# A change to a kernel

A Trainium2 kernel in raw Bass. Each change is traced through the code before it is run; then its result is given, and at the end why.

## The inputs

The reference program's inputs, by name, type and shape:

~~~text
x: float32 [1, 1024, 128]
ctx_768: float32 [1, 6404, 96]
L0_xattn_Wq: float32 [128, 128]
L0_xattn_bq: float32 [128]
L0_xattn_Wk: float32 [96, 128]
L0_xattn_bk: float32 [128]
L0_xattn_Wv: float32 [96, 128]
L0_xattn_bv: float32 [128]
L0_ffn_Wg: float32 [8, 128]
L0_ffn_ln_scale: float32 [8, 128]
L0_ffn_ln_bias: float32 [8, 128]
L0_ffn_W1: float32 [8, 128, 32]
L0_ffn_b1: float32 [8, 32]
L0_ffn_W2: float32 [8, 32, 128]
L0_ffn_b2: float32 [8, 128]
L1_xattn_Wq: float32 [128, 512]
L1_xattn_Wk: float32 [96, 512]
L1_xattn_Wv: float32 [96, 512]
L1_xattn_Wo: float32 [512, 128]
L1_xattn_bo: float32 [128]
L1_ffn_gw: float32 [128, 32]
L1_ffn_gb: float32 [32]
L1_ffn_w1: float32 [32, 128, 64]
L1_ffn_b1: float32 [32, 64]
L1_ffn_w3: float32 [32, 128, 64]
L1_ffn_b3: float32 [32, 64]
L1_ffn_w2: float32 [32, 64, 128]
L1_ffn_b2: float32 [32, 128]
L1_ffn_sw1: float32 [128, 128]
L1_ffn_sb1: float32 [128]
L1_ffn_sw3: float32 [128, 128]
L1_ffn_sb3: float32 [128]
L1_ffn_sw2: float32 [128, 128]
L1_ffn_sb2: float32 [128]
~~~

## The kernel

This version passes the check below. Parts that the changes do not touch are left out, as marked.

~~~python
from contextlib import ExitStack
import concourse.bass as bass
from concourse import mybir
F32 = mybir.dt.float32
F32R = mybir.dt.float32r
BF16 = mybir.dt.bfloat16
U32 = mybir.dt.uint32
ALU = mybir.AluOpType
ACT = mybir.ActivationFunctionType
AX = mybir.AxisListType.X
P = 128
TOK = 1024
TT = TOK // P
HALF = TOK // 2
D = 128
KEYS = 6404
CD = 96
KT = 126
TILES = 51
CH = 3
CHUNKS = TILES // CH
ONES_AT, CLO_FIRST = TILES // 2, 2 * CH
CK = CH * KT
PADDED = TILES * KT
PAD_AT = KEYS - (TILES - 1) * KT
HEADS = 8
HD = 64
E0, H0 = 8, 32
EG0 = P // H0
G0 = E0 // EG0
E1, H1 = 32, 64
G1 = E1 * H1 // P
GROUPS, TOPK = 8, 4
EPS = 1e-5
PAD_SCORE = -1e30
PAIR_W = 3 * P + 2
MARK, UNUSED = 9.0, -9.0
BANKS_S = 5
B_KEYS = 2
PAIRS = ((3, 4), (5, 6))
B_MAX = 3
B_AUX, B_ACC = 5, 7
B_SHIFT = 1
B_QUERIES, QUERIES_AT = 1, 5
B_SUMS = (1, 1, 1, 1, 1, 1, 5, 0)
BATCH, BATCH_AT = 4, 7
LAST_OUT = ((3, 4), (1, 7))
FIRST_PAIRS, FIRST_KP = ((0, 1), (2, 3), (6, 7)), 4
GT = 4
GROUPS_H = -(-TILES // GT)
STEPS = TT // 2
TWO_STEPS = GROUPS_H // 2 * STEPS
FIRST_STEPS = TWO_STEPS + STEPS
KEYS_AT = (3, 6, 8, 10, 13, 15, 18, 20, 22, 24)
QUERIES_FIRST = (16, 21)
LOWEST = -3.0e38
EARLY = (3, 3, 5)
B_LOGITS, B_HIDDEN, B_SPREAD, B_MASK = 0, (1, 2, 3, 6), (5, 1, 2, 3), (7, 0)
PAIRS1 = G1 + 1
ITEMS = 2 * PAIRS1
AHEAD_UP = 12
HIDDEN1 = AHEAD_UP + 2
W_SLOTS = 4
LOADS = (0, 2, 5, 10, PAIRS1)
UP_BANKS = ((0, 2), (1, 3), (4, 5))
B_TURN, B_TURN_V, B_GATE, B_CHOICE, B_Y, B_GATING = 4, 0, 4, 4, 6, 3
RING = 16
AHEAD = RING - 1
PROBS = 2 * GT
LAST_ROWS = KEYS - (TILES - 1) * KT
def group_tiles(c):
    return min(GT, TILES - c * GT)
def rows_of(t):
    return LAST_ROWS if t == TILES - 1 else KT
def block_tiles(b):
    return range(b * GT, b * GT + group_tiles(b))
def projected_in(h, b):
    group = GROUPS_H * h + b + AHEAD
    return group if group < GROUPS_H * HEADS else None
def group_parts(g):
    n = group_tiles(g % GROUPS_H)
    return (0, slice(0, 2)), (1, slice(2, n))
def sums_kept(h):
    return min(2 * h + 2, 2 * HEADS - 3)
def queries_kept(h):
    return 2 * h - 3
def score_bank(t, half):
    return (2 * (t % GT) + half) % BANKS_S
def adds_to(h, t):
    return TILES * h + max(t, 1)
def key_bank(g):
    return FIRST_KP + g % 2 if g < EARLY[0] else FIRST_KP
def steps_in(h, b):
    group = GROUPS_H * h + b + AHEAD - 1
    if group >= GROUPS_H * HEADS:
        return [], [], []
    steps = [group * STEPS + i for i in range(STEPS)]
    middle = [GROUPS_H * STEPS + b] if h == 0 and b < STEPS else []
    return steps[:2], middle, steps[2:]
def up_set(k):
    return k % 3 if k < 9 else (k - 9) % 2
def up_before(k):
    return max((n for n in range(k) if up_set(n) == up_set(k)), default=None)
def by_vector(h, t):
    return h == HEADS - 1 or t % GT == GT - 1
def vector_done(h, t):
    before = h * (TILES // GT)
    return before + (max(t, 1) if h == HEADS - 1 else (t + 1) // GT)
def vector_adds(h, t):
    before = h * (TILES // GT)
    return before + (max(t, 1) if h == HEADS - 1 else t // GT + 1)
def build_program(nc, x, ctx_rows, ctx_t, a_wq, a_bq, a_wkt, a_bk, a_wv, a_bv,
# ... lines 113 to 116 left out
    with ExitStack() as ctx:
        def sb(name, shape, dt=F32):
            return ctx.enter_context(nc.sbuf_tensor(name, shape, dt))
        def sem(name):
            return ctx.enter_context(nc.semaphore(name))
        def sems(name, n):
            return [sem(f"{name}{i}") for i in range(n)]
        sums_dram = nc.dram_tensor("sums_scratch", [2, 2, HALF], F32, kind="Internal").ap()
        rden_dram = nc.dram_tensor("rden_scratch", [2, 2, HALF], F32, kind="Internal").ap()
        v_dram = nc.dram_tensor("v_scratch", [TILES, KT, HEADS * HD], F32, kind="Internal").ap()
        ps = ctx.enter_context(nc.psum_tensor("ps", [P, 8, HALF], F32))
# ... lines 128 to 159 left out
        in_x, in_a, in_wv, in_f0, in_c, in_f1 = (sem(f"in_{n}") for n in ("x", "a", "wv", "f0", "c", "f1"))
        in_id = sem("in_id")
        in_ctx = sems("in_ctx", CH)
        consts = sem("consts")
        ln_stats, ln_var, ln_std, ln_rstd, ln_out = (sem(f"ln_{n}") for n in ("stats", "var", "std", "rstd", "out"))
        tr_psum, tr_act, tr_dve = sem("tr_psum"), sem("tr_act"), sem("tr_dve")
        max_scored, max_reduced = sem("max_scored"), sem("max_reduced")
        slot_keys, attended = sems("slot_keys", CH), sems("attended", CH)
        scored, exped = sems("scored", 2 * CH), sems("exped", 2 * CH)
        shifted = sem("shifted")
        a_q, a_qsb, a_qhi, a_qlo, a_rows, a_chi, a_clo, a_wvs, a_qcopy, a_acczero, a_o, a_out, a_rsum, a_x = (
            sem(f"a_{n}") for n in ("q", "qsb", "qhi", "qlo", "rows", "chi", "clo", "wvs", "qcopy", "acczero",
                                    "o", "out", "rsum", "x"))
        a_plo0, a_av0 = sems("a_plo0", CH), sems("a_av0", CH)
        a_rhi = sems("a_rhi", CH)
        a_cslot, a_vproj, a_vevac, a_vout = (sems(f"a_{n}", CH) for n in ("cslot", "vproj", "vevac", "vout"))
        f_pe, f_step, f_w, f_biassb, f_gelu, f_masktsb, f_masked, f_x = (
            sem(f"f_{n}") for n in ("pe", "step", "w", "biassb", "gelu", "masktsb", "masked", "x"))
        PE_BIAS, PE_LOGITS, PE_HIDDEN, PE_MASK, PE_SPREAD, PE_OUT = 1, 2, (3, 4, 6, 7), 5, 8, 12
        ring_rows = sem("ring_rows")
        c_qproj, c_qhi, c_qlo, c_qlow, c_kp, c_khi, c_kfull = (
            sem(f"c_{n}") for n in ("qproj", "qhi", "qlo", "qlow", "kp", "khi", "kfull"))
        a_ones = sem("a_ones")
        c_klo_first, c_klo = sem("c_klo_first"), sem("c_klo")
        c_wq, c_wk, c_vload = sems("c_wq", 2), sems("c_wk", 2), sems("c_vload", 2)
        c_max, c_reduced, c_found, c_row, c_shift = (
            sem(f"c_{n}") for n in ("max", "reduced", "found", "row", "shift"))
        c_scored, c_exped, c_attended, c_sum, c_sumd = (
            sem(f"c_{n}") for n in ("scored", "exped", "attended", "sum", "sumd"))
        c_acc, c_sums, c_rden, c_out, c_x, c_bo = (sem(f"c_{n}") for n in ("acc", "sums", "rden", "out", "x", "bo"))
        c_kept, c_turn = sem("c_kept"), sem("c_turn")
        c_neg, c_over = sem("c_neg"), sem("c_over")
        a_lo, a_padd = sems("a_lo", CH), sems("a_padd", CH)
        g_step, g_logits, g_exp, g_cw, g_cwt, g_cwtsb, g_spread_ready, g_store = (
            sem(f"g_{n}") for n in ("step", "logits", "exp", "cw", "cwt", "cwtsb", "spread_ready", "store"))
# ... lines 195 to 201 left out
        def over_ctx(*shape):
            n, at = 1, used[0]
            for m in shape:
                n *= m
            used[0] += n
            flat = ctx_mem[:, at:at + n]
            return flat.rearrange("p (a b) -> p a b", a=shape[0]) if len(shape) == 2 else flat
        gl, gp, cw = over_ctx(TT, E1), over_ctx(TT, E1), over_ctx(TT, E1)
        gm, gs = over_ctx(TT), over_ctx(TT)
        pmax, pmin, qmax, qmin, keep = (over_ctx(TT, GROUPS) for _ in range(5))
        x3_t = over_ctx(TOK)
        with ExitStack() as first:
            def sb_a(name, shape, dt=F32):
                return first.enter_context(nc.sbuf_tensor(name, shape, dt))
            keys_hl = sb_a("keys_hl", [P, TILES, 2, KT], F32R)
            kslot = sb_a("kslot", [P, CH, 2, KT], F32R)
            vslot = sb_a("vslot", [KT, CH, P])
            probs0 = sb_a("probs0", [KT, CH, TOK])
            q_max = sb_a("q_max", [P, TOK], F32R)
            q_all2 = sb_a("q_all2", [P, 2, TOK], F32R)
            q_shift2 = sb_a("q_shift2", [P, 2, TOK], F32R)
            q_pad = sb_a("q_pad", [97, TOK], F32R)
            wv1_hi = sb_a("wv1_hi", [P, HEADS * HD], F32R)
            wv1_lo = sb_a("wv1_lo", [P, HEADS * HD], F32R)
            v_stage = sb_a("v_stage", [KT, CH, HALF])
            chunk_max0 = sb_a("chunk_max0", [P, TT, GROUPS_H])
            wq0 = sb_a("wq0", [P, D])
            bq0 = sb_a("bq0", [P, 1])
            wkt0 = sb_a("wkt0", [P, CD + 1])
            wv0 = sb_a("wv0", [CD + 1, D + 1])
            rsum0 = sb_a("rsum0", [P, 4, 2])
            f0w = sb_a("f0w", [P, 3 * 256 + 8 * 3 + 2 + 2 + 8 * 8])
            w2_0 = sb_a("w2_0", [P, G0, D])
            b2_0 = sb_a("b2_0", [E0, D])
            spread0 = sb_a("spread0", [E0, G0, P])
            mask0 = sb_a("mask0", [P, TT, E0])
            idx8 = sb_a("idx8", [P, TT, 8], U32)
            idxf8 = sb_a("idxf8", [P, TT, 8])
            spread0_r = sb_a("spread0_r", [E0, G0, P], F32R)
            mask_r = sb_a("mask_r", [E0, TOK], F32R)
        mask_t = mask_r[:, :].bitcast(F32)
        w1_in = f0w[:, 0:256]
# ... lines 244 to 255 left out
        with ExitStack() as second:
            def sb_b(name, shape, dt=F32):
                return second.enter_context(nc.sbuf_tensor(name, shape, dt))
# ... lines 259 to 269 left out
        with ExitStack() as third:
            def sb_c(name, shape, dt=F32):
                return third.enter_context(nc.sbuf_tensor(name, shape, dt))
# ... lines 273 to 289 left out
        def f32(ap):
            return ap.bitcast(F32)
        def halves(ap):
            return ap.rearrange("p (a b) -> p a b", a=2)
        def cols(half):
            return slice(half * HALF, (half + 1) * HALF)
        def context_lo(eng, first, end, done):
            part = slice(first, end)
            eng.wait_ge(a_chi, (end - 1) // CHUNKS + 1)
            eng.tensor_tensor(keys_hl[0:CD, part, 1, :], ctx_f.rearrange("p (n k) -> p n k", k=KT)[:, part, :],
                              f32(keys_hl[0:CD, part, 0, :]), ALU.subtract).then_inc(done, 1)
        def flat(ap):
            return ap.rearrange("p a b -> p (a b)")
        def tile_cols(t):
            return slice(t * P, (t + 1) * P)
        @block.sync
        def _(sp):
# ... lines 307 to 311 left out
            for q in range(CH):
                part = slice(q * CHUNKS * KT, (q + 1) * CHUNKS * KT)
                sp.dma_start(ctx_f[:, part], ctx_t[:, part]).then_inc(in_ctx[q], 16)
                if q == 0:
                    sp.dma_start(wv1_f, c_wv_in).then_inc(in_wv, 16)
            for dst, src in ((w1_in, f0_w1), (sc0, f0_scale), (bi0, f0_bias), (wgt, f0_wgt), (b1_0, f0_b1),
                             (w2_0[:, :, :], f0_w2), (b2_0[:, :], f0_b2), (spread0[:, :, :], spread0_in),
                             (iota[:, :], iota_in)):
                sp.dma_start(dst, src).then_inc(in_f0, 16)
            for dst, src in ((wo1[:, :, :], c_wo_in), (bo1[:, :], c_bo_in),
                             (diag[:, :], ident_in[0:TT, 0:TT])):
                sp.dma_start(dst, src).then_inc(in_c, 16)
            for h in range(2):
                sp.dma_start(wq1[:, h, :], c_wq_in[h]).then_inc(c_wq[h], 16)
                sp.dma_start(wk1[:, h, :], c_wk_in[h]).then_inc(c_wk[h], 16)
            for j in range(CH):
                sp.dma_start(vslot[:, j, 0:CD], crow_v[j]).then_inc(a_cslot[j], 16)
            with sp.Fori(0, CHUNKS) as g:
                k1 = sp.snap(g + 1)
                for j in range(CH):
                    sp.wait_ge(a_vevac[j], k1)
                    sp.dma_start(v_dram[bass.ds(g * CH + j, 1)].rearrange("a p c -> p (a c)"),
                                 v_stage[:, j, :]).then_inc(a_vout[j], 16)
            with sp.Fori(0, CHUNKS - 1) as g:
                k1 = sp.snap(g + 1)
                for j in range(CH):
                    sp.wait_ge(a_lo[j], k1)
                    sp.dma_start(vslot[:, j, 0:CD],
                                 crow_v[bass.ds(g * CH + CH + j, 1)].rearrange("a p c -> p (a c)")).then_inc(a_cslot[j], 16)
            for j in range(CH):
                sp.wait_ge(a_vout[j], 16 * CHUNKS)
            sp.wait_ge(f_x, 1)
            for h in range(2):
                sp.dma_start(v_tiles[:, h], v_dram_v[h]).then_inc(c_vload[h], 16)
            def next_weights(h):
                sp.wait_ge(c_qproj, 2 * (h - 1))
                sp.dma_start(wq1[:, h % 2, :], c_wq_in[h]).then_inc(c_wq[h % 2], 16)
                sp.wait_ge(c_kp, GROUPS_H * (h - 1))
                sp.dma_start(wk1[:, h % 2, :], c_wk_in[h]).then_inc(c_wk[h % 2], 16)
            def turn_sums(h):
                sp.wait_ge(c_kept, sums_kept(h))
                sp.dma_start(sums_dram[h % 2], spread_sums[0:P:HD, h % 2, :]).then_inc(c_turn, 16)
                sp.wait_ge(c_turn, 80 * h + 16)
                sp.dma_start(sum_cols[:, :], sums_dram[h % 2].rearrange("a (p j) -> (a p) j", j=TT)).then_inc(c_turn, 16)
                sp.wait_ge(c_rden, 2 * h + 1)
                sp.dma_start(rden_dram[h % 2].rearrange("a (p j) -> (a p) j", j=TT), rden[:, :]).then_inc(c_turn, 16)
                sp.wait_ge(c_turn, 80 * h + 48)
                for half in range(2):
                    sp.dma_start(spread_sums[half * HD:(half + 1) * HD, h % 2, :],
                                 rden_dram[h % 2, half:half + 1, :].to_broadcast([HD, HALF])).then_inc(c_turn, 16)
            next_weights(2)
            for h in range(2, HEADS + 1):
# ... lines 364 to 383 left out
        def _(pool):
# ... lines 385 to 400 left out
            pool.memset(wv0[CD:CD + 1, D:D + 1], 1.0).then_inc(a_rows, 1)
            pool.wait_ge(ln_out, TT)
            context_lo(pool, 0, CLO_FIRST, a_clo)
            pool.wait_ge(a_wvs, 1)
# ... lines 405 to 423 left out
            with pool.Fori(0, CHUNKS) as g:
                k1 = pool.snap(g + 1)
                for j in range(CH):
                    pool.wait_ge(a_rhi[j], k1)
                    pool.wait_ge(a_lo[(j - 1) % CH], k1 if j else g)
                    pool.tensor_tensor(rows_lo[:, j, :], vslot[:, j, 0:CD + 1], f32(rows_hi[:, j, :]),
                                       ALU.subtract).then_inc(a_lo[j], 1)
            pool.wait_ge(attended[CH - 1], CHUNKS)
            pool.memset(f32(q_low[0:HD, :, :]), 0.0).then_inc(ring_rows, 1)
            for g in range(AHEAD):
# ... lines 434 to 438 left out
                if g == EARLY[-1]:
                    pool.wait_ge(ln_out, 3 * TT)
                    pool.wait_ge(in_c, 48)
                    pool.tensor_tensor(x_tok[:, :, :], x_tok[:, :, :], bo1[:, :].unsqueeze(1).to_broadcast([P, TT, D]),
                                       ALU.add).then_inc(c_bo, 1)
                    pool.wait_ge(c_bo, 1)
                if g == AHEAD - 1:
                    pool.memset(f32(ring[0:HD, g:RING, :, 1, :]), 0.0).then_inc(ring_rows, 1)
                    pool.wait_ge(ring_rows, 2 * g + 2)
                    pool.memset(f32(ring[0:TT, g:RING, :, 1, :]), 1.0).then_inc(ring_rows, 1)
                else:
                    pool.memset(f32(ring[0:HD, g, :, 1, :]), 0.0).then_inc(ring_rows, 1)
                    pool.wait_ge(ring_rows, 2 * g + 2)
                    pool.memset(f32(ring[0:TT, g, :, 1, :]), 1.0).then_inc(ring_rows, 1)
                if g >= EARLY[-1]:
                    continue
                pool.wait_ge(ring_rows, 2 * g + 3)
                pool.wait_ge(c_kfull, g + 1)
                if g == 1:
                    pool.wait_ge(ln_out, 2 * TT)
                pool.tensor_tensor(ring[HD:P, g, 0:n, 1, :], k_full[:, g % 2, 0:n, :], f32(ring[HD:P, g, 0:n, 0, :]),
                                   ALU.subtract).then_inc(c_klo_first, 1)
            def normalize(h):
                pool.wait_ge(c_turn, 80 * h + 80)
                pool.wait_ge(c_acc, h + 1)
                pool.tensor_tensor(acc[:, h % BATCH, :], acc[:, h % BATCH, :], spread_sums[:, h % 2, :],
                                  ALU.mult).then_inc(c_rden, 1)
            def queries_lo(h, half):
                raw = spread_sums[half * HD:(half + 1) * HD, (h + 1) % 2, :]
                pool.wait_ge(c_kept, queries_kept(h))
                if half == 0:
                    pool.wait_ge(c_qhi, 2 * h + 2)
                    hi = q_heads[0:HD, h % 3, cols(half)]
                else:
                    pool.wait_ge(c_qlow, h + 1)
                    hi = q_low[HD:P, h % 3, cols(half)]
                pool.tensor_tensor(q_heads[HD:P, h % 3, cols(half)], raw, f32(hi), ALU.subtract).then_inc(c_qlo, 1)
            for h in range(HEADS):
# ... lines 477 to 501 left out
                if h < HEADS - 1:
                    pool.wait_ge(c_sum, adds_to(h, TILES - 1))
                    pool.wait_ge(c_sumd, vector_done(h, TILES - 1))
                    pool.tensor_tensor(sums[:, HALF:TOK], sums[:, HALF:TOK], psums_v[:, h % 2, :], ALU.add).then_inc(c_sum, 1)
            pool.wait_ge(c_attended, TILES * HEADS)
            pool.wait_ge(c_sum, adds_to(HEADS - 1, TILES - 1))
# ... lines 508 to 516 left out
        def _(act):
            def std_of(n, twice=False):
                act.wait_ge(ln_var, n + 1)
                if twice:
                    act.activation(std[:, :], mean_var[:, :, 1], ACT.Sqrt, bias=eps2_col[:, :],
                                   scale=1.0 + EPS).then_inc(ln_std, 1)
                else:
                    act.activation(std[:, :], mean_var[:, :, 1], ACT.Sqrt, bias=eps_col[:, :]).then_inc(ln_std, 1)
            def turned(n, dst):
                act.wait_ge(tr_psum, 2 * n + 1)
                act.copy(dst[:, 0:HALF], ps[:, 6, :]).then_inc(tr_act, 1)
            act.wait_ge(consts, 4)
            act.activation(first_std[:, :], zero_col[:, :], ACT.Sqrt, bias=eps_col[:, :])
            std_of(0)
            turned(0, xn_t)
            def context_hi(q):
                part = slice(q * CHUNKS, (q + 1) * CHUNKS)
                act.wait_ge(in_ctx[q], 16)
                act.copy(keys_hl[0:CD, part, 0, :],
                         ctx_f.rearrange("p (n k) -> p n k", k=KT)[:, part, :]).then_inc(a_chi, 1)
            context_hi(0)
            act.wait_ge(in_wv, 16)
            act.copy(wv1_hi[0:CD, :], wv1_f).then_inc(a_wvs, 1)
            for half in range(2):
                act.wait_ge(a_q, 3 + half)
                act.copy(q_max[0:CD + 1, cols(half)], ps[0:CD + 1, 6 + half, :]).then_inc(a_qhi, 1)
            act.copy(halves(q_raw), ps[0:CD, 6:8, :]).then_inc(a_qlo, 1)
            for n in range(TILES):
                g, j = divmod(n, CH)
                act.wait_ge(a_vproj[j], g + 1)
                if g:
                    act.wait_ge(a_vout[j], 16 * g)
                act.copy(v_stage[:, j, :], ps[0:KT, 4 + j, :]).then_inc(a_vevac[j], 1)
                if n in (1, 5):
                    context_hi(n // 4 + 1)
            act.activation(first_std[:, :], zero_col[:, :], ACT.Exp)
            def exp0(jj, kv, kp):
                act.wait_ge(a_padd[jj], kp)
                act.wait_ge(a_plo0[jj], kp)
                for half in range(2):
                    u = 2 * jj + half
                    act.wait_ge(scored[u], kv)
                    act.activation(probs0[:, jj, cols(half)], ps[0:KT, u, :], ACT.Exp, scale=float(D) ** -0.5)
            def exp0_hi(jj, kv, kp):
                for half in range(2):
                    u = 2 * jj + half
                    act.wait_ge((a_av0, attended)[half][(jj - 1) % CH], kv if jj else kp)
                    act.activation(p_hi[:, cols(half)], ps[0:KT, u, :], ACT.Exp,
                                   scale=float(D) ** -0.5).then_inc(exped[u], 1)
            def exp_tiles(k, k1, k2):
                exp0(1, k1, k)
                exp0_hi(0, k1, k)
                exp0(2, k1, k)
                exp0_hi(1, k1, k)
                if k2 is not None:
                    exp0(0, k2, k1)
                exp0_hi(2, k1, k)
            exp0(0, 1, 0)
            with act.Fori(0, CHUNKS - 1) as g:
                exp_tiles(g, act.snap(g + 1), act.snap(g + 2))
            exp_tiles(CHUNKS - 1, CHUNKS, None)
            act.wait_ge(attended[CH - 1], CHUNKS)
            act.copy(o0[:, 0:HALF], ps[0:CD + 1, 6, :]).then_inc(a_o, 1)
            def k_first(g, by_vector=False):
                n = group_tiles(g % GROUPS_H)
                act.wait_ge(c_kp, g + 1)
                act.copy(ring[:, g, 0:n, 0, :],
                         ps[:, key_bank(g), 0:n * KT].rearrange("p (n k) -> p n k", k=KT)).then_inc(c_khi, 1)
                if by_vector:
                    return
                if g >= 2:
                    act.wait_ge(c_klo_first, g - 1)
                act.copy(k_full[:, g % 2, 0:n, :],
                         ps[HD:P, key_bank(g), 0:n * KT].rearrange("p (n k) -> p n k", k=KT)).then_inc(c_kfull, 1)
            act.wait_ge(in_f0, 16 * 9)
            act.copy(spread0_r[:, :, :], spread0[:, :, :]).then_inc(f_w, 1)
            for j in range(CH):
                act.wait_ge(a_vout[j], 16 * CHUNKS)
            k_first(0)
            std_of(1, twice=True)
            for g in range(1, EARLY[0]):
                k_first(g)
            turned(1, xn_t)
            for g in range(EARLY[0], EARLY[1]):
                k_first(g)
            act.wait_ge(f_biassb, 1)
            for n in range(2 * G0):
                g, half = n // 2, n % 2
                if n == 2:
                    act.wait_ge(f_pe, PE_MASK)
                    for part in range(2):
                        ins = act.copy(mask_r[:, cols(part)], ps[0:E0, B_MASK[part], :])
                    ins.then_inc(f_masktsb, 1)
                act.wait_ge(f_pe, PE_HIDDEN[n])
# ... lines 611 to 616 left out
            def q_hi(h, half, bank):
                act.wait_ge(c_qproj, 2 * h + half + 1)
                act.copy(q_heads[:, h % 3, cols(half)], ps[:, bank, :]).then_inc(c_qhi, 1)
            def q_rows(h):
                act.wait_ge(c_qhi, 2 * h + 2)
                act.copy(q_low[HD:P, h % 3, :], f32(q_heads[0:HD, h % 3, :])).then_inc(c_qlow, 1)
            def k_hi_parts(g, bank):
                act.wait_ge(c_kp, g + 1)
                for part, tiles in group_parts(g):
                    for half in range(2):
                        ins = act.copy(ring[half * HD:(half + 1) * HD, g % RING, tiles, 0, :],
                                       ps[part * HD:(part + 1) * HD, bank, 0:(tiles.stop - tiles.start) * KT]
                                       .rearrange("p (n k) -> p n k", k=KT))
                ins.then_inc(c_khi, 1)
            def acc_out(h):
                act.wait_ge(c_attended, TILES * (h + 1))
                if h >= BATCH:
                    act.wait_ge(c_out, 1)
                act.copy(acc[:, h % BATCH, :], ps[:, B_ACC, :]).then_inc(c_acc, 1)
            def sums_out(h):
                act.wait_ge(c_sums, h + 1)
                act.copy(spread_sums[:, h % 2, :], ps[:, B_SUMS[h], :]).then_inc(c_kept, 1)
            def queries_out(h):
                act.wait_ge(c_qproj, 2 * h + 2)
                if h >= 3:
                    act.wait_ge(c_rden, 2 * (h - 2))
                act.copy(spread_sums[:, (h + 1) % 2, :], ps[:, B_QUERIES, :]).then_inc(c_kept, 1)
            def queries_hi(h, low):
                act.wait_ge(c_kept, queries_kept(h))
                for half in range(2):
                    dst = q_low[HD:P, h % 3, cols(half)] if low else q_heads[0:HD, h % 3, cols(half)]
                    ins = act.copy(dst, spread_sums[half * HD:(half + 1) * HD, (h + 1) % 2, :])
                    if not low:
                        ins.then_inc(c_qhi, 1)
                if low:
                    ins.then_inc(c_qlow, 1)
# ... lines 653 to 699 left out
            def w_hi(m):
                act.wait_ge(g_load[sum(m >= first for first in LOADS[1:])], 16)
                if m >= W_SLOTS:
                    act.wait_ge(g_u, 2 * (m - W_SLOTS) + 2)
                act.copy(w_parts[:, m % W_SLOTS, 0, :], pair_w[:, m, 0:2 * P]).then_inc(g_whi, 1)
            act.wait_ge(in_f1, 16 * 5)
            act.copy(spread1[0:2 * E1, :, :], spread_raw[0:2 * E1, :, :])
# ... lines 707 to 713 left out
            act.wait_ge(tr_psum, 7)
            act.copy(x_hi[:, 0:HALF], ps[:, B_TURN, :]).then_inc(g_xhi, 1)
            act.wait_ge(tr_psum, 8)
            act.copy(xn_t[:, HALF:TOK], ps[:, B_TURN + 1, :]).then_inc(tr_act, 1)
            act.copy(x_hi[:, HALF:TOK], ps[:, B_TURN + 1, :]).then_inc(g_xhi, 1)
            for m in range(2, W_SLOTS):
                w_hi(m)
            act.wait_ge(g_exp, 1)
            act.activation(gp, gp, ACT.Exp).then_inc(g_exp, 1)
            def silu_of(k):
                m = k // 2
                act.wait_ge(g_u, k + 1)
                if k >= HIDDEN1:
                    act.wait_ge(g_y, k - HIDDEN1 + 1)
                act.activation(hidden1[:, k % HIDDEN1, :], ps[:, UP_BANKS[up_set(k)][0], :], ACT.Silu,
                               bias=pair_w[:, m, 3 * P:3 * P + 1]).then_inc(g_silu, 1)
            def gates_out(half):
                for part in (0, 2):
                    act.copy(cw_parts[part * E1:(part + 1) * E1, cols(half)],
                             ps[0:E1, B_CHOICE + half, :]).then_inc(g_cwtsb, 1)
            for k in range(ITEMS):
                silu_of(k)
                if k < AHEAD_UP:
                    act.copy(gate_way[:, k, :], ps[:, UP_BANKS[up_set(k)][1], :]).then_inc(g_out, 1)
                if k == AHEAD_UP - 3:
                    act.wait_ge(g_cwt, 1)
# ... lines 740 to 744 left out
        def _(dve):
            def layernorm(n, src, dst):
# ... lines 747 to 759 left out
                for t in range(TT):
                    dve.tensor_scalar(dst[:, t, :], src[:, t, :], mean_var[:, t, 0:1], rstd[:, t:t + 1],
                                      ALU.subtract, ALU.mult).then_inc(ln_out, 1)
            def turned(n, dst):
                dve.wait_ge(tr_psum, 2 * n + 2)
                dve.tensor_copy(dst[:, HALF:TOK], ps[:, 7, :]).then_inc(tr_dve, 1)
            dve.memset(f32(keys_hl[CD:CD + 1, 0:ONES_AT, 0, :]), 1.0).then_inc(a_ones, 1)
            dve.wait_ge(in_x, 16)
# ... lines 768 to 780 left out
            def fill0(n, j):
                dve.tensor_copy(kslot[0:CD + 1, j, :, :].rearrange("p a k -> p (a k)"),
                                f32(keys_hl[0:CD + 1, bass.ds(n, 1), :, :]).rearrange("p n a k -> p (n a k)")
                                ).then_inc(slot_keys[j], 1)
# ... lines 785 to 788 left out
            for half in range(2):
                dve.tensor_tensor(q_shift[CD:CD + 1, cols(half)], ps[CD:CD + 1, 3 + half, :], f32(q_max[CD:CD + 1, cols(half)]),
                                  ALU.add).then_inc(shifted, 1)
            dve.wait_ge(a_vevac[CH - 1], CHUNKS)
            dve.memset(ps[:, 6:8, :], 0.0).then_inc(a_acczero, 1)
            def context_rows_hi(j, k, k16):
                dve.wait_ge(a_cslot[j], k16)
                dve.wait_ge(attended[j], k)
                dve.tensor_copy(rows_hi[:, j, :], vslot[:, j, 0:CD + 1]).then_inc(a_rhi[j], 1)
            def probs_lo(j, k1):
                for half in range(2):
                    dve.wait_ge(exped[2 * j + half], k1)
                    dve.tensor_tensor(p_lo[:, cols(half)], probs0[:, j, cols(half)], f32(p_hi[:, cols(half)]),
                                      ALU.subtract).then_inc((a_plo0, a_padd)[half][j], 1)
            with dve.Fori(0, CHUNKS - 1) as g:
# ... lines 804 to 806 left out
                for j in range(CH):
                    context_rows_hi(j, g, k16)
                    probs_lo(j, k1)
                    dve.wait_ge(scored[2 * j + 1], k1)
                    fill0(n1 + j, j)
            for j in range(CH):
                context_rows_hi(j, CHUNKS - 1, 16 * CHUNKS)
                probs_lo(j, CHUNKS)
            dve.wait_ge(attended[CH - 1], CHUNKS)
            dve.tensor_copy(o0[:, HALF:TOK], ps[0:CD + 1, 7, :]).then_inc(a_o, 1)
            dve.wait_ge(in_f0, 16 * 9)
            w1_e = w1_in.rearrange("p (e j) -> p e j", e=E0)
# ... lines 819 to 869 left out
            def q_lo(h, half, bank):
                dve.wait_ge(c_qhi, 2 * h + half + 1)
                q = q_heads[HD:P, h % 3, cols(half)]
                dve.tensor_tensor(q, ps[HD:P, bank, :], f32(q), ALU.subtract).then_inc(c_qlo, 1)
            def k_lo(g, bank):
                dve.wait_ge(c_khi, g + 1)
                for part, tiles in group_parts(g):
                    rows = slice(part * HD, (part + 1) * HD)
                    ins = dve.tensor_tensor(ring[HD:P, g % RING, tiles, 1, :],
                                            ps[rows, bank, 0:(tiles.stop - tiles.start) * KT]
                                            .rearrange("p (n k) -> p n k", k=KT),
                                            f32(ring[rows, g % RING, tiles, 0, :]), ALU.subtract)
                ins.then_inc(c_klo, 1)
            def maxima(step, count, banks):
                g, i = step // STEPS, 2 * (step % STEPS)
                h, c = divmod(g, GROUPS_H)
                dve.wait_ge(c_max, 2 * count + 2)
                dve.tensor_reduce(chunk_max[:, h % 2, i:i + 2, c], ps[:, banks[0]:banks[1] + 1, 0:group_tiles(c) * KT], AX,
                                  ALU.max).then_inc(c_reduced, 1)
            def row_maxima(h, count):
                dve.wait_ge(c_reduced, count)
                groups = chunk_max[:, h % 2, :, :] if h else chunk_max[:, 0, :, 0:GROUPS_H:2]
                dve.tensor_reduce(row_max[:, :], groups, AX, ALU.max).then_inc(c_found, 1)
            def shift(h, bank):
                dve.wait_ge(c_row, h + 2)
                for half in range(2):
                    tiles = TT // 2
                    dve.tensor_tensor(q_low[0:TT, h % 3, cols(half)].rearrange("p (t c) -> p t c", c=P),
                                      ps[0:TT, bank, 0:P].unsqueeze(1).to_broadcast([TT, tiles, P]),
                                      diag[:, half * tiles:(half + 1) * tiles].unsqueeze(2).to_broadcast([TT, tiles, P]),
                                      ALU.mult).then_inc(c_shift, 1)
            def reciprocals(h):
                if h:
                    dve.wait_ge(c_rden, 2 * h)
                if h < HEADS - 1:
                    dve.wait_ge(c_turn, 80 * h + 32)
                    dve.reciprocal(rden[:, :], sum_cols[:, :]).then_inc(c_rden, 1)
                else:
                    dve.wait_ge(c_sums, h + 1)
                    dve.reciprocal(rden[:, :], ps[:, B_SUMS[h], 0:TT]).then_inc(c_rden, 1)
            def add_outputs(n):
                dve.wait_ge(c_out, n + 1)
                if n == 0:
                    dve.wait_ge(c_bo, 1)
                for half in range(2):
                    tiles = slice(half * (TT // 2), (half + 1) * (TT // 2))
                    ins = dve.tensor_tensor(x_tok[:, tiles, :],
                                            ps[:, PAIRS[1][half], :].rearrange("p (t d) -> p t d", d=D),
                                            x_tok[:, tiles, :], ALU.add)
                ins.then_inc(c_x, 1)
            def add_last_output():
                dve.wait_ge(c_rden, 2 * HEADS - 1)
                for t in range(TT):
                    u, half = divmod(t, 2)
                    t = half * (TT // 2) + u
                    dve.wait_ge(c_out, 3 + u // 2)
                    ins = dve.scalar_tensor_tensor(out=x_tok[:, t, :], in0=ps[:, LAST_OUT[u // 2][half], tile_cols(u)],
                                                   scalar=rden[:, t:t + 1], in1=x_tok[:, t, :], op0=ALU.mult, op1=ALU.add)
                ins.then_inc(c_x, 1)
# ... lines 929 to 947 left out
            def k_lo_early(g):
                n = group_tiles(g % GROUPS_H)
                dve.wait_ge(c_khi, g + 1)
                if g == EARLY[-1]:
                    dve.wait_ge(ring_rows, 2 * g + 2)
                dve.tensor_tensor(ring[HD:P, g, 0:n, 1, :], ps[HD:P, key_bank(g), 0:n * KT].rearrange("p (n k) -> p n k", k=KT),
                                  f32(ring[HD:P, g, 0:n, 0, :]), ALU.subtract).then_inc(c_klo_first, 1)
# ... lines 955 to 962 left out
            def add_rows(h, t):
# ... lines 964 to 975 left out
                else:
                    dve.tensor_tensor(sums, probs[0:KT, (n - 1) % PROBS, HALF:TOK], new, ALU.add).then_inc(c_sumd, 1)
            count = GROUPS_H * STEPS
            for h in range(HEADS):
# ... lines 980 to 1016 left out
            dve.wait_ge(tr_psum, 7)
            dve.tensor_copy(xn_t[:, 0:HALF], ps[:, B_TURN_V, :]).then_inc(tr_dve, 1)
            for half in range(2):
                dve.wait_ge(g_xhi, half + 1)
# ... lines 1021 to 1023 left out
            def link(ins):
                steps[0] += 1
                ins.then_inc(g_step, 1)
                dve.wait_ge(g_step, steps[0])
            dve.wait_ge(g_logits, 1)
            logits = ps[:, B_GATING, 0:TT * E1].rearrange("p (t e) -> p t e", e=E1)
            def over(col, *shape):
                return col.unsqueeze(len(shape)).to_broadcast([P, *shape])
# ... lines 1032 to 1049 left out
            def first_four(values, width, marked):
                for t in range(TT):
                    ins = dve.max(top8[:, t, :], values[:, t, :])
                link(ins)
                link(dve.memset(top8[:, :, TOPK:8], UNUSED))
                for t in range(TT):
                    ins = dve.match_replace(marked[:, t, :], top8[:, t, :], values[:, t, :], MARK)
                link(ins)
# ... lines 1058 to 1063 left out
            def joined(k):
                m, slot = k // 2, hidden1[:, k % HIDDEN1, :]
                if k < AHEAD_UP:
                    dve.wait_ge(g_out, k + 1)
                    way, done = gate_way[:, k, :], g_early
                else:
                    dve.wait_ge(g_silu, k + 1)
                    way, done = ps[:, UP_BANKS[up_set(k)][1], :], g_late
                dve.scalar_tensor_tensor(out=slot, in0=way, scalar=pair_w[:, m, 3 * P + 1:3 * P + 2], in1=slot,
                                         op0=ALU.add, op1=ALU.mult).then_inc(done, 1)
            def weighted(j):
                k = j + 2
                slot = hidden1[:, k % HIDDEN1, :]
                if k < AHEAD_UP:
                    dve.wait_ge(g_early, k + 1)
                else:
                    dve.wait_ge(g_late, k - AHEAD_UP + 1)
                dve.wait_ge(g_gate, j + 1)
                dve.tensor_tensor(slot, ps[:, B_GATE + j % 2, :], slot, ALU.mult).then_inc(g_hg, 1)
# ... lines 1083 to 1100 left out
        def _(pe):
            def turn(n, src, layernorm=None):
                for t in range(TT):
                    if layernorm is not None:
                        pe.wait_ge(ln_out, layernorm * TT + t + 1)
                    ins = pe.transpose(ps[:, 6 + t // 4, tile_cols(t % 4)], src[:, t, :], ident[:, :])
                    if t % 4 == 3:
                        ins.then_inc(tr_psum, 1)
            def idle(n, bank, width=P):
                for _ in range(n):
                    pe.matmul(ps[:, bank, 0:width], ident[:, :], ident[:, 0:width], start=True, stop=True)
            def turn_idling(n, src, layernorm, bank):
                for t in range(TT):
                    pe.wait_ge(ln_out, layernorm * TT + t + 1)
                    ins = pe.transpose(ps[:, 6 + t // 4, tile_cols(t % 4)], src[:, t, :], ident[:, :])
                    if t % 4 == 3:
                        ins.then_inc(tr_psum, 1)
                    if t < TT - 1:
                        idle(1, bank, HD)
            def turned(n):
                pe.wait_ge(tr_act, n + 1)
                pe.wait_ge(tr_dve, n + 1)
# ... lines 1123 to 1134 left out
            def values0(n):
# ... lines 1136 to 1138 left out
                if n in (0, CLO_FIRST, CHUNKS, 2 * CHUNKS):
                    pe.wait_ge(a_clo, (0, CLO_FIRST, CHUNKS, 2 * CHUNKS).index(n) + 1)
                if n == CH - 1:
                    pe.wait_ge(a_qlo, 1)
                if g:
                    pe.wait_ge(a_vevac[j], g)
                v = ps[0:KT, 4 + j, :]
                pe.matmul(v, keys_hl[0:CD, n, 0, :], wv1_hi[0:CD, :], start=True, stop=False)
                pe.matmul(v, keys_hl[0:CD, n, 0, :], wv1_lo[0:CD, :], start=False, stop=False)
                pe.matmul(v, keys_hl[0:CD, n, 1, :], wv1_hi[0:CD, :], start=False, stop=True).then_inc(a_vproj[j], 1)
            pe.wait_ge(a_ones, 2)
            pe.wait_ge(a_rows, 1)
            for g in range(GROUPS_H):
                n = group_tiles(g)
                for i in range(TT):
                    if g == 0 and i % (TT // 2) == 0:
                        pe.wait_ge(a_qhi, 2 * i // TT + 1)
                    if i == 0:
                        pe.wait_ge(a_chi, (g * GT + n - 1) // CHUNKS + 1)
                    pair = (TT * g + i) // 2
                    if i % 2 == 0 and pair >= 2:
# ... lines 1160 to 1168 left out
            pe.wait_ge(c_found, 1)
            pe.wait_ge(a_vevac[0], CHUNKS)
            for t in range(TT):
                ins = pe.matmul(ps[CD:CD + 1, B_MAX + t // 4, tile_cols(t % 4)], row_max[:, t:t + 1], neg_ident[:, :],
# ... lines 1173 to 1175 left out
            def scores0(jj, kv, kp, first=False):
                pe.wait_ge(slot_keys[jj], kv)
                for half in range(2):
                    u = 2 * jj + half
                    if first:
                        pe.wait_ge(shifted, half + 1)
                    pe.wait_ge(exped[u], kp)
                    s = ps[0:KT, u, :]
                    pe.matmul(s, kslot[0:CD + 1, jj, 0, :], q_shift[0:CD + 1, cols(half)], start=True, stop=False)
                    pe.matmul(s, kslot[0:CD, jj, 0, :], q_all[0:CD, cols(half)], start=False, stop=False)
                    pe.matmul(s, kslot[0:CD + 1, jj, 1, :], q_pad[0:CD + 1, cols(half)], start=False,
                              stop=True).then_inc(scored[u], 1)
            def attend0(j, k1):
                pe.wait_ge(a_lo[j], k1)
                for half in range(2):
                    o = ps[0:CD + 1, 6 + half, :]
                    pe.wait_ge((a_plo0, a_padd)[half][j], k1)
                    pe.matmul(o, rows_hi[:, j, :], p_hi[:, cols(half)], start=False, stop=False, skip_group_check=True)
                    pe.matmul(o, rows_lo[:, j, :], p_hi[:, cols(half)], start=False, stop=False, skip_group_check=True)
                    pe.matmul(o, rows_hi[:, j, :], p_lo[:, cols(half)], start=False, stop=False,
                              skip_group_check=True).then_inc((a_av0, attended)[half][j], 1)
            pe.wait_ge(a_qlo, 2)
            def chunk0(k, k1, k2):
                scores0(2, k1, k)
                attend0(0, k1)
                if k2 is not None:
                    scores0(0, k2, k1)
                attend0(1, k1)
                if k2 is not None:
                    scores0(1, k2, k1)
                attend0(2, k1)
            scores0(0, 1, 0, first=True)
            scores0(1, 1, 0)
            pe.wait_ge(a_vevac[CH - 1], CHUNKS)
            pe.wait_ge(a_acczero, 1)
            with pe.Fori(0, CHUNKS - 1) as g:
# ... lines 1212 to 1249 left out
            def hidden(n):
                g, half = n // 2, n % 2
                pe.matmul(ps[:, B_HIDDEN[n], :], w1s[:, tile_cols(g)], xn_t[:, cols(half)], start=True, stop=True).then_inc(f_pe, 1)
# ... lines 1253 to 1268 left out
            def out(t):
                return ps[:, B_MASK[t // 4], tile_cols(t % 4)]
# ... lines 1271 to 1286 left out
            def q_proj(h, half, bank):
                if half == 0:
                    pe.wait_ge(c_wq[h % 2], 16 * (h // 2 + 1))
                pe.matmul(ps[:, bank, :], wq1[:, h % 2, :], xn_t[:, cols(half)], start=True, stop=True).then_inc(c_qproj, 1)
            def q_proj_parts(h):
                pe.wait_ge(c_wq[h % 2], 16 * (h // 2 + 1))
                for half in range(2):
                    pe.matmul(ps[half * HD:(half + 1) * HD, B_QUERIES, :], wq1[:, h % 2, 0:HD], xn_t[:, cols(half)],
                              start=True, stop=True).then_inc(c_qproj, 1)
            def k_proj_parts(g, bank):
                h, c = divmod(g, GROUPS_H)
                if c == 0:
                    pe.wait_ge(c_wk[h % 2], 16 * (h // 2 + 1))
                for part, tiles in group_parts(g):
                    at, width = (c * GT + tiles.start) * KT, (tiles.stop - tiles.start) * KT
                    ins = pe.matmul(ps[part * HD:(part + 1) * HD, bank, 0:width], wk1[:, h % 2, 0:HD],
                                    ctx_f[:, at:at + width], start=True, stop=True)
                ins.then_inc(c_kp, 1)
            def max_scores(step, banks):
                g, i = step // STEPS, 2 * (step % STEPS)
                h, c = divmod(g, GROUPS_H)
                pe.wait_ge(c_khi, g + 1)
                pe.wait_ge(c_qhi, 2 * h + 2)
                pe.wait_ge(c_qlow, h + 1)
                for half, q in enumerate((q_heads, q_low)):
                    rows = slice(half * HD, (half + 1) * HD)
                    pe.matmul(ps[:, banks[half], 0:group_tiles(c) * KT], q[rows, h % 3, tile_cols(i + half)],
                              ring[rows, g % RING, 0:group_tiles(c), 0, :], start=True, stop=True).then_inc(c_max, 1)
            def row_shift(h, bank):
                pe.wait_ge(c_found, h + 2)
                pe.matmul(ps[0:TT, bank, 0:P], row_max[:, :], neg_ident[:, :], start=True, stop=True).then_inc(c_row, 1)
# ... lines 1318 to 1362 left out
            def project_last():
                for u in range(TT // 2):
                    for half in range(2):
                        rows = slice(half * HD, (half + 1) * HD)
                        ins = pe.matmul(ps[:, LAST_OUT[u // 2][half], tile_cols(u)], acc[rows, (HEADS - 1) % BATCH, tile_cols(u)],
                                        wo1[rows, HEADS - 1, :], start=True, stop=True)
                    if u % 2:
                        ins.then_inc(c_out, 1)
            def sum_rows(h):
                pe.wait_ge(c_sum, adds_to(h, TILES - 1 if h == HEADS - 1 else TILES))
                pe.wait_ge(c_sumd, vector_done(h, TILES - 1))
                if h < HEADS - 1:
                    for half in range(2):
                        ins = pe.matmul(ps[half * HD:(half + 1) * HD, B_SUMS[h], :], ones[0:KT, 0:HD], psums[:, h % 2, cols(half)],
                                        start=True, stop=True)
                else:
                    for t in range(TT):
                        rows = psums[:, h % 2, tile_cols(t)] if t < TT // 2 else psums_v[:, h % 2, tile_cols(t - TT // 2)]
                        ins = pe.matmul(ps[:, B_SUMS[h], t:t + 1], rows, ones[0:KT, 0:1], start=True, stop=True)
                ins.then_inc(c_sums, 1)
            def project_out(h, banks, first, last):
                for u in range(TT // 2):
                    for half in range(2):
                        rows = slice(half * HD, (half + 1) * HD)
                        ins = pe.matmul(ps[:, banks[half], tile_cols(u)], acc[rows, h % BATCH, tile_cols(u)], wo1[rows, h, :],
                                        start=(first and u == 0), stop=last, skip_group_check=True)
                return ins
# ... lines 1390 to 1394 left out
            def first_products(c, i, banks, q_rows, start, stop):
                pe.wait_ge(c_khi, c + 1)
                for half, q in enumerate(q_rows):
                    rows = slice(half * HD, (half + 1) * HD)
                    ins = pe.matmul(ps[:, banks[half], 0:group_tiles(c) * KT], q[rows, tile_cols(i + half)],
                                    ring[rows, c % RING, 0:group_tiles(c), 0, :], start=start, stop=stop)
                    if stop:
                        ins.then_inc(c_max, 1)
# ... lines 1403 to 1496 left out
            def warm(n, bank, width=2 * D):
                for _ in range(n):
                    pe.matmul(ps[:, bank, 0:width], ident[:, :], wo1.rearrange("p h d -> p (h d)")[:, 0:width],
                              start=True, stop=True)
# ... lines 1501 to 1506 left out
            for t in range(TT):
                pe.wait_ge(ln_out, 3 * TT + t + 1)
                for bank in (B_TURN, B_TURN_V):
                    ins = pe.transpose(ps[:, bank + t // 4, tile_cols(t % 4)], xn[:, t, :], ident[:, :])
# ... lines 1511 to 1542 left out
            def gate(j):
                if j < 2:
                    pe.wait_ge(g_spread_ready, j + 1)
                    pe.wait_ge(g_cwtsb, 2 * j + 2)
                else:
                    pe.wait_ge(g_hg, j - 1)
                pe.matmul(ps[:, B_GATE + j % 2, :], spread1[:, j // 2, :], cw_parts[:, cols(j % 2)], start=True,
                          stop=True).then_inc(g_gate, 1)
            def down(k):
                if k < 2:
                    pe.wait_ge(g_early, k + 1)
                else:
                    pe.wait_ge(g_hg, k - 1)
                pe.matmul(ps[:, B_Y + k % 2, :], pair_w[:, k // 2, 2 * P:3 * P], hidden1[:, k % HIDDEN1, :], start=False,
                          stop=(k >= ITEMS - 2), skip_group_check=True).then_inc(g_y, 1)
# ... lines 1558 to 1579 left out
def kernel(**inputs):
# ... lines 1581 to 1605 left out
    arrays = {
# ... lines 1607 to 1626 left out
        "c_bo": np.tile(a["L1_xattn_bo"], (P, 1)),
        "f1_gw": a["L1_ffn_gw"],
        "f1_gb": np.tile(a["L1_ffn_gb"], (P, 1)),
# ... lines 1630 to 1633 left out
        "iota": np.tile(np.arange(E1, dtype=np.float32), (P, 1)),
# ... lines 1635 to 1639 left out
    args = [nc.dram_tensor(n, v.shape, mybir.dt.from_np(v.dtype), kind="ExternalInput").ap() for n, v in arrays.items()]
    out_t = nc.dram_tensor("out_t", [D, TOK], F32, kind="ExternalOutput").ap()
# ... lines 1642 to 1645 left out
~~~

## The check

Each version is built for the chip and then run in the instruction-level simulator with its race detector on. The run must end, and the outputs must be finite and agree with the reference within bounds. A version can fail by a data race, a semaphore race, a deadlock, NaN or inf, wrong values, a read of memory that it has not written, or a refusal by the build. The simulator fills memory that was never written with NaN and refuses most reads of bytes that still belong to an earlier tile.

## Change 1, to the kernel above

~~~diff
--- before.py
+++ after.py
@@ -20,6 +20,7 @@
 CH = 3
 CHUNKS = TILES // CH
 ONES_AT, CLO_FIRST = TILES // 2, 2 * CH
+V_STAGES = 6
 CK = CH * KT
 PADDED = TILES * KT
 PAD_AT = KEYS - (TILES - 1) * KT
@@ -223,7 +224,7 @@
             q_pad = sb_a("q_pad", [97, TOK], F32R)
             wv1_hi = sb_a("wv1_hi", [P, HEADS * HD], F32R)
             wv1_lo = sb_a("wv1_lo", [P, HEADS * HD], F32R)
-            v_stage = sb_a("v_stage", [KT, CH, HALF])
+            v_stage = sb_a("v_stage", [KT, V_STAGES, HALF])
             chunk_max0 = sb_a("chunk_max0", [P, TT, GROUPS_H])
             wq0 = sb_a("wq0", [P, D])
             bq0 = sb_a("bq0", [P, 1])
@@ -326,12 +327,10 @@
                 sp.dma_start(wk1[:, h, :], c_wk_in[h]).then_inc(c_wk[h], 16)
             for j in range(CH):
                 sp.dma_start(vslot[:, j, 0:CD], crow_v[j]).then_inc(a_cslot[j], 16)
-            with sp.Fori(0, CHUNKS) as g:
-                k1 = sp.snap(g + 1)
-                for j in range(CH):
-                    sp.wait_ge(a_vevac[j], k1)
-                    sp.dma_start(v_dram[bass.ds(g * CH + j, 1)].rearrange("a p c -> p (a c)"),
-                                 v_stage[:, j, :]).then_inc(a_vout[j], 16)
+            for n in range(TILES):
+                g, j = divmod(n, CH)
+                sp.wait_ge(a_vevac[j], g + 1)
+                sp.dma_start(v_dram[n], v_stage[:, n % V_STAGES, :]).then_inc(a_vout[j], 16)
             with sp.Fori(0, CHUNKS - 1) as g:
                 k1 = sp.snap(g + 1)
                 for j in range(CH):
@@ -454,8 +453,8 @@
                     continue
                 pool.wait_ge(ring_rows, 2 * g + 3)
                 pool.wait_ge(c_kfull, g + 1)
-                if g == 1:
-                    pool.wait_ge(ln_out, 2 * TT)
+                if g in (1, EARLY[-1] - 1):
+                    pool.wait_ge(ln_out, (2 if g == 1 else 3) * TT)
                 pool.tensor_tensor(ring[HD:P, g, 0:n, 1, :], k_full[:, g % 2, 0:n, :], f32(ring[HD:P, g, 0:n, 0, :]),
                                    ALU.subtract).then_inc(c_klo_first, 1)
             def normalize(h):
@@ -544,9 +543,9 @@
             for n in range(TILES):
                 g, j = divmod(n, CH)
                 act.wait_ge(a_vproj[j], g + 1)
-                if g:
-                    act.wait_ge(a_vout[j], 16 * g)
-                act.copy(v_stage[:, j, :], ps[0:KT, 4 + j, :]).then_inc(a_vevac[j], 1)
+                if n >= V_STAGES:
+                    act.wait_ge(a_vout[j], 16 * (g + 1 - V_STAGES // CH))
+                act.copy(v_stage[:, n % V_STAGES, :], ps[0:KT, 4 + j, :]).then_inc(a_vevac[j], 1)
                 if n in (1, 5):
                     context_hi(n // 4 + 1)
             act.activation(first_std[:, :], zero_col[:, :], ACT.Exp)
~~~

### Trace

1. The diff, hunk by hunk.
- Constant `V_STAGES = 6`.
- `v_stage` grows from `[KT, 3, HALF]` to `[KT, 6, HALF]`. That is 3 * 512 * 4 = 6144 bytes more per partition in the `first` stack.
- SP: the `Fori` over 17 chunks becomes 51 unrolled DMAs from slot `n % 6` to `v_dram[n]`. The semaphores are still `a_vevac[j]` and `a_vout[j]`, j = n % 3.
- Pool: at g == 4 a new wait `ln_out >= 3 * TT` comes before the `c_klo_first` subtraction. The wait at g == 1 is unchanged.
- ACT: the copy goes to slot `n % 6`. It waits on `a_vout[j]` only from n = 6, for `16 * (g + 1 - 2)`.

2. Shapes and operands. `v_dram` is `[51, 126, 512]`, so `v_dram[n]` is 126 x 512. `v_stage[:, n % 6, :]` is 126 x 512 fp32. They match, and there is no cast on the SP queue. The ACT copy reads `ps[0:KT, 4 + j, :]`, 512 columns of one bank, as before. The largest index is n = 50, giving slot 2, g = 16, j = 2. All are in range.

3. Does SP read a filled slot? For n = 0, SP waits `a_vevac[0] >= 1`, which ACT raises on its copy of n = 0. For n = 3 it waits `a_vevac[0] >= 2`, raised by the copy of n = 3 into slot 3. For n = 50 it waits `a_vevac[2] >= 17`. Only ACT raises `a_vevac[j]`, once per tile, and the increment is attached to the copy. The write before read is ordered by `sp.wait_ge(a_vevac[j], g + 1)`.

4. Does ACT refill a slot only after its DMA? The nominal counts:
- n = 6: slot 0, last held by n = 0, wait `a_vout[0] >= 16 * (2 + 1 - 2) = 16`.
- n = 7: slot 1, held by n = 1, `a_vout[1] >= 16`.
- n = 9: slot 3, held by n = 3, g = 3, `a_vout[0] >= 32`.
- n = 27: slot 3, held by n = 21, g = 9, `a_vout[0] >= 128`. Tile 21 is the eighth DMA on that semaphore, nominally 128.
- n = 50: slot 2, held by n = 44 (g = 14), `a_vout[2] >= 240`, the fifteenth DMA.
If DMAs completed one at a time, each value would name the right DMA. Whether they do is the next question.

5. How many DMAs on `a_vout[0]` can be in flight when ACT waits at n = 6? SP issues n = 0 after the copy of tile 0. It issues n = 3 once `a_vevac[0] >= 2`, and SP has no wait on `a_vout[0]` between them. The copy of n = 3 has no wait on `a_vout` either, because `if n >= V_STAGES` is false. So DMA 0 and DMA 3 can both be running, and both add to `a_vout[0]`. ACT then waits for 16.

In the old code the copy of n = 3 waited `a_vout[0] >= 16`, so `a_vevac[0]` could reach 2 only after DMA 0 had landed. There was one DMA in flight per semaphore, and each wait value had one possible source.

6. Does any queue order save it? Both DMAs are issued by SP. The Trainium skill's DMA page says that completion is not FIFO per issuing engine. It says that each participating SDMA engine posts its own +1, and that two DMAs in flight on one semaphore let a wait for the first pass early, because the second's increments fill the count. Here each copy has 126 partitions on both sides, so k = 14 and the sequencer writes 2 at once. With DMA 0 at, say, 12 and DMA 3 at 4, the semaphore reads 16. ACT then overwrites slot 0 while DMA 0 still reads it. Nothing else orders that write: PE's `a_vproj[0] >= 3` rests on `a_vevac[0] >= 2`, which says nothing of either DMA.

7. Does it recur? At n = 9 ACT waits `a_vout[0] >= 32`. DMA 3 and DMA 6 can be in flight, since SP issues n = 6 after `a_vevac[0] >= 3`, reached when DMA 0 is nominally done. The same holds for j = 1 and 2 and for every later trip. The pattern is structural: six slots on three semaphores.

8. The other readers of `a_vout` wait for the full total, `16 * CHUNKS` = 272 on each j (SP before the loads from `v_dram`, ACT before `k_first(0)`). All 17 DMAs must land for that, so these waits are sound. Elsewhere in the printed code, groups of DMAs on one semaphore are likewise awaited as a whole (`in_f0` at 144, `c_turn` at `80 * h + 80`). Repeated slots wait for a consumer of the landed data before reissue (`a_cslot[j]` through `a_lo[j]`). The new `a_vout` waits alone fall outside that.

9. Deadlock in the value loop? ACT at n = 6 needs DMA 0, which needs only the copy of n = 0. SP is in order and its wait for n never needs a later copy. PE's `a_vevac[j] >= g` is unchanged in meaning, and values0 is partly left out. The dependency never points forward.

10. The Pool wait at g = 4. `ln_out` reaching 24 was already demanded at g == EARLY[-1] = 5, one step later. The new wait holds back the fifth `c_klo_first` increment and the work behind it. Whether the third layernorm depends on that increment rests on layernorm and on DVE and PE lines left out. No printed line shows a cycle. It may concern memory shifted by the larger `v_stage`, but the layout lies in omitted lines and the overlap cannot be checked.

11. Space. The stack grows by 6 KiB, and the always-live tensors are omitted, so no total can be formed. A refusal cannot be shown or ruled out.

12. Weighing. The shown fault is the intermediate `a_vout[j]` wait that increments of two unordered DMAs can meet, first at n = 6. Its consequence would be a data race on `v_stage`, but the semaphore ambiguity is the cause and arises at the wait itself. It exists in program structure, with no dependence on a rare schedule. Memory layout and the Pool wait stay as smaller unknowns. The forecast is a semaphore race.

Verdict before the run: it fails with a semaphore race (chance of passing: 10 in 100).

### Result

The version failed with a semaphore race.

~~~text
SemaphoreRace: Activation (I-1881) waits for semaphore $172 a_vout0 >= 16, which can be met by SP (I-84) (incremented it to 16) and also by SP (I-90) (incremented it to 32): on hardware the wait may pass after either.
~~~

## Trying a fix

Steps 5 and 6 found it. SP (I-84), to 16, and SP (I-90), to 32, are the DMAs of tiles 0 and 3; Activation (I-1881) is ACT's wait at n = 6. SP must hold each store until its semaphore's previous store has landed, which needs no new semaphores.

~~~diff
--- before.py
+++ after.py
@@ -331,4 +331,6 @@
                 g, j = divmod(n, CH)
                 sp.wait_ge(a_vevac[j], g + 1)
+                if g:
+                    sp.wait_ge(a_vout[j], 16 * g)
                 sp.dma_start(v_dram[n], v_stage[:, n % V_STAGES, :]).then_inc(a_vout[j], 16)
             with sp.Fori(0, CHUNKS - 1) as g:
~~~

Tile 3's store now starts only after `a_vout[0] >= 16`, so its increments follow those counted by ACT at n = 6; the same holds for every later trip and j. The six slots stay, and each new wait needs only an issued DMA, so no cycle arises. The remaining risk is a second fault behind the larger `v_stage` or the Pool wait at g = 4, whose memory layout rests on left-out lines. Chance of passing: 78 in 100.

The patched version passed the check.

The run confirms in the simulator, not on a chip, that the wait closes the fault, and that the larger `v_stage` and the Pool wait at g = 4 pass together with it; neither was tested alone. The patch adds more order than needed: stores n and n - 3 use different slots but cannot overlap, and a held store blocks SP's later ones. "SP must hold each store" is too strong: one `a_vout` semaphore per slot, with the waits counted anew, would also leave at most one store in flight on each.

## Why change 1 failed

The rule comes from the message and from the Trainium skill's DMA page: DMA completion is not FIFO per issuing engine, so a wait for one DMA's count does not prove that it has finished if another DMA on that semaphore may be in flight together with it. Before the change, ACT's `if g: act.wait_ge(a_vout[j], 16 * g)` protected these lines. A chip could be harmed: ACT may overwrite a slot that its DMA still reads (not run).

The trace in hindsight. Step 5 decided it, and step 6 supplied the completion rule; the arithmetic of steps 4 and 6 holds when recounted. Step 10's link between the Pool wait and shifted memory, and its open dependence on layernorm, rested on left-out lines, as did the missing space total of step 11. The patched version keeps both the wider `v_stage` and the Pool wait at g = 4, so neither the space nor that wait fails the build or the simulator; why the Pool wait was added stays open.

To carry over. When a DMA staging buffer gains slots, check each wait for less than a completion semaphore's full count: every DMA on that semaphore that the wait does not count must be ordered after the wait or after the DMAs that it counts. Semaphores that grow with the slots, or a wait before each DMA for the previous one, are two ways to get this. If two DMAs on one semaphore can be in flight together, a wait for the first one's count does not prove that the first has finished.
